# Query projection handed over in two halves, context transpose reordered, and bulk input loads moved later on the SP queue

A Trainium2 kernel in raw Bass, reviewed for correctness before it was run.

## The reference

~~~python
import numpy as np
import jax
import jax.numpy as jnp
def _softmax(x, axis=-1):
    return jax.nn.softmax(x, axis=axis)
def _gelu(x):
    return jax.nn.gelu(x, approximate=True)
def _silu(x):
    return jax.nn.silu(x)
def _sigmoid(x):
    return jax.nn.sigmoid(x)
def _layernorm(x, axis=-1, eps=1e-05):
    m = jnp.mean(x, axis=axis, keepdims=True)
    v = jnp.var(x, axis=axis, keepdims=True)
    return (x - m) / jnp.sqrt(v + eps)
def _scatter_add(tgt, idx, src, axis=0):
    return tgt.at[idx].add(src)
def _segment_sum(src, seg, n):
    return jax.ops.segment_sum(src, seg, n)
kernel_name = 'mk_xattn_ffn_d1_seqx_r2_4be80b'
def setup_inputs(seed: int=0):
    np.random.seed(seed)
    _w = jnp.asarray
    def _rec_inputs():
        import jax
        import jax.numpy as jnp
        _rk = jax.random.key(seed)
        x = -0.0002928 + 1 * jax.random.normal(jax.random.fold_in(_rk, 1), (2, 2048, 512), jnp.float32)
        _lenS = 2048 - jax.random.randint(jax.random.fold_in(_rk, 7), (2,), 0, max(1, 2048 // 4) + 1, jnp.int32)
        _lenS2 = 77 - jax.random.randint(jax.random.fold_in(_rk, 8), (2,), 0, max(1, 77 // 4) + 1, jnp.int32)
        _ctx_1024P = jax.random.normal(jax.random.fold_in(_rk, 11), (2, 16, 512), jnp.float32)
        _ctx_1024c = jax.random.dirichlet(jax.random.fold_in(_rk, 511), 0.3 * jnp.ones((16,), jnp.float32), (2, 77))
        _ctx_1024t = jnp.einsum('bsk,bkd->bsd', _ctx_1024c, _ctx_1024P)
        _ctx_1024t = _ctx_1024t * jax.lax.rsqrt(jnp.mean(jnp.square(_ctx_1024t)) + 1e-12) * 0.953939
        ctx_1024 = -1.39393e-06 + 0.999914 * (_ctx_1024t + 0.3 * jax.random.normal(jax.random.fold_in(_rk, 611), (2, 77, 512), jnp.float32))
        return (x, ctx_1024)
    x, ctx_1024 = _rec_inputs()
    def _L0_xattn_setup():
        import jax, jax.numpy as jnp
        import numpy as np
        D_MODEL = 512
        N_HEADS = 16
        D_K = D_MODEL // N_HEADS
        key = jax.random.key(seed)
        ks = jax.random.split(key, 11)
        B, L, S = (2, 1024, 1024)
        scale = 1.0 / np.sqrt(D_MODEL)
        return {'x_q': jax.random.normal(ks[0], (B, L, D_MODEL), jnp.float32), 'x_k': jax.random.normal(ks[1], (B, S, D_MODEL), jnp.float32), 'x_v': jax.random.normal(ks[2], (B, S, D_MODEL), jnp.float32), 'W_Q': jax.random.normal(ks[3], (D_MODEL, D_MODEL), jnp.float32) * scale, 'b_Q': jax.random.normal(ks[4], (D_MODEL,), jnp.float32) * 0.01, 'W_K': jax.random.normal(ks[5], (D_MODEL, D_MODEL), jnp.float32) * scale, 'b_K': jax.random.normal(ks[6], (D_MODEL,), jnp.float32) * 0.01, 'W_V': jax.random.normal(ks[7], (D_MODEL, D_MODEL), jnp.float32) * scale, 'b_V': jax.random.normal(ks[8], (D_MODEL,), jnp.float32) * 0.01, 'W_O': jax.random.normal(ks[9], (D_MODEL, D_MODEL), jnp.float32) * scale, 'b_O': jax.random.normal(ks[10], (D_MODEL,), jnp.float32) * 0.01}
    _L0_xattn_all = _L0_xattn_setup()
    _L0_xattn_in = {k: v for k, v in _L0_xattn_all.items() if k in ('W_Q', 'b_Q', 'W_K', 'b_K', 'W_V', 'b_V', 'W_O', 'b_O')}
    del _L0_xattn_all
    def _L0_ffn_setup():
        import jax, jax.numpy as jnp
        import numpy as np
        D_MODEL = 512
        DEPTH = 8
        M = 2 ** DEPTH
        N_INTERNAL = M - 1
        B, T = (8, 2048)
        def _leaf_probs(gate):
            BT = gate.shape[0]
            lp = jnp.ones((BT, M), dtype=gate.dtype)
            for level in range(DEPTH):
                n = 2 ** level
                half = M // (2 * n)
                g = gate[:, n - 1:2 * n - 1]
                f = jnp.stack([1.0 - g, g], axis=-1)
                f = jnp.broadcast_to(f[..., None], (BT, n, 2, half))
                lp = lp * f.reshape(BT, M)
            return lp
        key = jax.random.key(seed)
        ks = jax.random.split(key, 7)
        x = jax.random.normal(ks[0], (B, T, D_MODEL), dtype=jnp.float32)
        Wq = jax.random.normal(ks[1], (D_MODEL, D_MODEL), dtype=jnp.float32) * 0.02
        routers = jax.random.normal(ks[2], (N_INTERNAL, D_MODEL), dtype=jnp.float32) * 0.02
        leaf_keys = jax.random.normal(ks[3], (M, D_MODEL), dtype=jnp.float32) * 0.02
        leaf_values = jax.random.normal(ks[4], (M, D_MODEL), dtype=jnp.float32) * 0.02
        Wout_w = jax.random.normal(ks[5], (D_MODEL, D_MODEL), dtype=jnp.float32) * 0.02
        Wout_b = jax.random.normal(ks[6], (D_MODEL,), dtype=jnp.float32) * 0.02
        return {'x': x, 'Wq': Wq, 'routers': routers, 'leaf_keys': leaf_keys, 'leaf_values': leaf_values, 'Wout_w': Wout_w, 'Wout_b': Wout_b}
    _L0_ffn_all = _L0_ffn_setup()
    _L0_ffn_in = {k: v for k, v in _L0_ffn_all.items() if k in ('Wq', 'routers', 'leaf_keys', 'leaf_values', 'Wout_w', 'Wout_b')}
    del _L0_ffn_all
    return {'x': x, 'ctx_1024': ctx_1024, 'L0_xattn_W_Q': _L0_xattn_in['W_Q'], 'L0_xattn_b_Q': _L0_xattn_in['b_Q'], 'L0_xattn_W_K': _L0_xattn_in['W_K'], 'L0_xattn_b_K': _L0_xattn_in['b_K'], 'L0_xattn_W_V': _L0_xattn_in['W_V'], 'L0_xattn_b_V': _L0_xattn_in['b_V'], 'L0_xattn_W_O': _L0_xattn_in['W_O'], 'L0_xattn_b_O': _L0_xattn_in['b_O'], 'L0_ffn_Wq': _L0_ffn_in['Wq'], 'L0_ffn_routers': _L0_ffn_in['routers'], 'L0_ffn_leaf_keys': _L0_ffn_in['leaf_keys'], 'L0_ffn_leaf_values': _L0_ffn_in['leaf_values'], 'L0_ffn_Wout_w': _L0_ffn_in['Wout_w'], 'L0_ffn_Wout_b': _L0_ffn_in['Wout_b']}
def reference(x, ctx_1024, L0_xattn_W_Q, L0_xattn_b_Q, L0_xattn_W_K, L0_xattn_b_K, L0_xattn_W_V, L0_xattn_b_V, L0_xattn_W_O, L0_xattn_b_O, L0_ffn_Wq, L0_ffn_routers, L0_ffn_leaf_keys, L0_ffn_leaf_values, L0_ffn_Wout_w, L0_ffn_Wout_b):
    import jax
    import jax.numpy as jnp
    def _L0_xattn_ref(x_q, x_k, x_v, W_Q, b_Q, W_K, b_K, W_V, b_V, W_O, b_O):
        import jax, jax.numpy as jnp
        import numpy as np
        D_MODEL = 512
        N_HEADS = 16
        D_K = D_MODEL // N_HEADS
        B, L, _ = x_q.shape
        S = x_k.shape[1]
        H, dk = (N_HEADS, D_K)
        Q = (x_q @ W_Q + b_Q).reshape(B, L, H, dk).transpose(0, 2, 1, 3)
        K = (x_k @ W_K + b_K).reshape(B, S, H, dk).transpose(0, 2, 1, 3)
        V = (x_v @ W_V + b_V).reshape(B, S, H, dk).transpose(0, 2, 1, 3)
        scores = jnp.einsum('bhld,bhsd->bhls', Q, K) / jnp.sqrt(jnp.float32(dk))
        attn = jax.nn.softmax(scores, axis=-1)
        ctx = jnp.einsum('bhls,bhsd->bhld', attn, V)
        ctx = ctx.transpose(0, 2, 1, 3).reshape(B, L, H * dk)
        out = ctx @ W_O + b_O
        return out
    def _L0_ffn_ref(x, Wq, routers, leaf_keys, leaf_values, Wout_w, Wout_b):
        import jax, jax.numpy as jnp
        import numpy as np
        D_MODEL = 512
        DEPTH = 8
        M = 2 ** DEPTH
        N_INTERNAL = M - 1
        B, T = (8, 2048)
        def _leaf_probs(gate):
            BT = gate.shape[0]
            lp = jnp.ones((BT, M), dtype=gate.dtype)
            for level in range(DEPTH):
                n = 2 ** level
                half = M // (2 * n)
                g = gate[:, n - 1:2 * n - 1]
                f = jnp.stack([1.0 - g, g], axis=-1)
                f = jnp.broadcast_to(f[..., None], (BT, n, 2, half))
                lp = lp * f.reshape(BT, M)
            return lp
        Bv, Tv, d = x.shape
        q = jnp.einsum('btd,ed->bte', x, Wq)
        q_flat = q.reshape(Bv * Tv, d)
        gate = jax.nn.sigmoid(q_flat @ routers.T)
        leaf_prob = _leaf_probs(gate)
        ret = (leaf_prob @ leaf_values).reshape(Bv, Tv, d)
        return jnp.einsum('btd,ed->bte', ret, Wout_w) + Wout_b
    x = x + _L0_xattn_ref(_layernorm(x, axis=-1), ctx_1024, ctx_1024, L0_xattn_W_Q, L0_xattn_b_Q, L0_xattn_W_K, L0_xattn_b_K, L0_xattn_W_V, L0_xattn_b_V, L0_xattn_W_O, L0_xattn_b_O)
    x = x + _L0_ffn_ref(_layernorm(x, axis=-1), L0_ffn_Wq, L0_ffn_routers, L0_ffn_leaf_keys, L0_ffn_leaf_values, L0_ffn_Wout_w, L0_ffn_Wout_b)
    return x
_drawn_inputs = setup_inputs
def setup_inputs(seed=0):
    import zlib
    import numpy as np
    out = dict(_drawn_inputs(seed))
    spreads = {}
    factors = {'L0_xattn_b_Q': 8.0,
     'L0_xattn_b_K': 8.0,
     'L0_xattn_b_V': 6.784,
     'L0_xattn_b_O': 6.252,
     'L0_ffn_Wq': 8.0,
     'L0_ffn_routers': 8.0,
     'L0_ffn_leaf_values': 8.0,
     'L0_ffn_Wout_w': 8.0,
     'L0_ffn_Wout_b': 3.165}
    for name, (base, spread) in spreads.items():
        noise = np.random.default_rng([zlib.crc32(name.encode()), seed]).standard_normal(out[name].shape)
        drawn = base * np.exp(spread * noise) if base else spread * noise
        out[name] = jnp.asarray(drawn.astype(out[name].dtype))
    for name, factor in factors.items():
        out[name] = (out[name] * factor).astype(out[name].dtype)
    return out
~~~

## The kernel before

This version passed the check below.

Parts that the change does not touch are left out, as marked.

~~~python
from contextlib import ExitStack
import numpy as np
import concourse.bass as bass
from concourse import mybir
F32 = mybir.dt.float32
F16 = mybir.dt.float16
ALU = mybir.AluOpType
ACT = mybir.ActivationFunctionType
AX_X = mybir.AxisListType.X
RMAX = bass.bass_isa.ReduceOp.max
P = 128
B, L, S, D = 2, 2048, 77, 512
H, DK = 16, 32
KC = D // P
NT = B * L // P
TPB = NT // B
XQ = 4
NQ = NT // XQ
HG = P // DK
NG = H // HG
GS = HG * S
RC = 3
CR = -(-GS // RC)
VW = DK + 1
DEPTH = 8
M = 2 ** DEPTH
NI = M - 1
LC = M // P
NP = NT // 2
TARGET = 64.0
ROOT = 2.0 ** 15
EPS = 1e-5
PASSES = [(0, 0), (1, 0), (0, 1)]
def build(nc, x, ctxT, W_Q, b_Q, W_K, b_K, W_V, b_V, W_O, b_O, Wq, routersT, leafvT, WoutT, Wout_b,
          eye, eye16, ones_cols, out):
    ctx = ExitStack()
    with ctx:
        def sb(name, shape, dt=F32):
            return ctx.enter_context(nc.sbuf_tensor(name, shape, dt))
        def sem(name):
            return ctx.enter_context(nc.semaphore(name))
        xs = sb("xs", [P, NT * D])
        ident = sb("ident", [P, P])
        ident16 = sb("ident16", [P, P], F16)
# ... lines 45 to 48 left out
        fq_f = sb("fq_f", [P, KC, D])
        wout_f = sb("wout_f", [P, KC, D])
        rt_f = sb("rt_f", [P, KC, NI])
        lf_f = sb("lf_f", [P, KC, M])
        cT = sb("cT", [P, KC, B * S])
        bq_c = sb("bq_c", [P, KC])
# ... lines 55 to 101 left out
        bank = ctx.enter_context(nc.psum_tensor("bank", [P, 8, 512], F32))
        def tile_of_x(i):
            return xs[:, bass.ds(i * D, D)]
        small_in, bv_in, cT_in, wk_in, wq_in, wv_in, wo_in = (sem(n) for n in (
            "small_in", "bv_in", "cT_in", "wk_in", "wq_in", "wv_in", "wo_in"))
        fq_in, rt_in, wout_in, lf_in, bo_in, bout_in = (sem(n) for n in (
            "fq_in", "rt_in", "wout_in", "lf_in", "bo_in", "bout_in"))
        x_in = [sem(f"x_in{q}") for q in range(NQ)]
        x_here = sem("x_here")
        consts_set, pool_consts = sem("consts_set"), sem("pool_consts")
# ... lines 112 to 118 left out
        wo_scaled = sem("wo_scaled")
        bq_scaled, gf_done, dq_set = sem("bq_scaled"), sem("gf_done"), sem("dq_set")
        vd_zero, vd_ones, vd_in = sem("vd_zero"), sem("vd_ones"), sem("vd_in")
        kd_zero = sem("kd_zero")
        stats_done, aggr_done, veps_done, rstd_done, xn_done, xnh_done, xnl_done, xb_done = (sem(n) for n in (
            "stats_done", "aggr_done", "veps_done", "rstd_done", "xn_done", "xnh_done", "xnl_done", "xb_done"))
        xT_mm, xT_ready, q_mm, qf_done, qh_done, ql_done = (sem(n) for n in (
            "xT_mm", "xT_ready", "q_mm", "qf_done", "qh_done", "ql_done"))
        s_mm, max_done, sub_done, exp_done, pT_mm, pTh_done, pTl_done, pv_mm = (sem(n) for n in (
            "s_mm", "max_done", "sub_done", "exp_done", "pT_mm", "pTh_done", "pTl_done", "pv_mm"))
# ... lines 129 to 139 left out
        WQ_, K_, V_, WO_, G_, LV_ = range(6)
        DQ_EXP, DQ_OUT, DQ_TANH, DQ_MIX = range(4)
        x_v = x.rearrange("b (q p t) d -> (b q) p (t d)", p=P, t=XQ)
        out_v = out.rearrange("b (q p t) d -> (b q) p (t d)", p=P, t=XQ)
        def chunked(w):
            return w.rearrange("(c p) n -> p c n", p=P)
        def s_bank(n2):
            return bank[:, n2, 0:GS]
        def pT_bank(n2):
            return bank[0:CR, 2 + n2, 0:RC * P]
        def o_bank(half):
            return bank[:, 4 + half, 0:H // 2 * VW]
        tr_bank = bank[:, 6, :].bitcast(F16)
        qw_bank = bank[:, 7, :]
        def iterations_a(eng, body, body_b):
# ... lines 155 to 159 left out
            for par in range(2):
                body(TPB + par, par, 1, par)
            with eng.Fori(TPB // 2 + 1, NT // 2 - 1) as j:
                for par in range(2):
                    body(2 * j + par, par, 1, 1)
            for i in range(NT - 2, NT):
                body(i, i % 2, 1, 1)
            for j in range(-2, 0):
                body_b(j, j % 2, j // 2)
            for i in range(NT, NT + 2):
                body(i, i % 2, 1, 1)
            body_b(0, 0, 0)
        def has(i, *offs):
            return not isinstance(i, int) or all(0 <= i + o < NT for o in offs)
        def iterations_b(eng, body):
            for j in range(1, 4):
                body(j, j % 2, j // 2)
            with eng.Fori(2, NQ - 1) as q:
                for par in range(2):
                    body(2 * q + par, par, q)
            for j in range(NP - 2, NP + 3):
                body(j, j % 2, j // 2)
        def has_b(j, *offs):
            return not isinstance(j, int) or all(0 <= j + o < NP for o in offs)
        block = ctx.enter_context(nc.Block())
        @block.sync
        def _(sp):
            sp.dma_start(cT[:], chunked(ctxT)).then_inc(cT_in, 16)
            sp.dma_start(wk_f[:], chunked(W_K)).then_inc(wk_in, 16)
            sp.dma_start(wq_f[:], chunked(W_Q)).then_inc(wq_in, 16)
            sp.dma_start(wv_f[:], chunked(W_V)).then_inc(wv_in, 16)
            sp.dma_start(xs[:, 0:XQ * D], x_v[0]).then_inc(x_in[0], 16)
            sp.dma_start(wo_f[:], chunked(W_O)).then_inc(wo_in, 16)
            sp.dma_start(fq_f[:], chunked(Wq)).then_inc(fq_in, 16)
            sp.dma_start(rt_f[:], chunked(routersT)).then_inc(rt_in, 16)
            sp.dma_start(xs[:, XQ * D:2 * XQ * D], x_v[1]).then_inc(x_in[1], 16)
            sp.dma_start(wout_f[:], chunked(WoutT)).then_inc(wout_in, 16)
            sp.dma_start(lf_f[:], chunked(leafvT)).then_inc(lf_in, 16)
            for q in range(2, NQ):
                sp.dma_start(xs[:, q * XQ * D:(q + 1) * XQ * D], x_v[q]).then_inc(x_in[q], 16)
            sp.wait_ge(x_in[0], 16)
            sp.sem_inc(x_here, 1)
            sp.wait_ge(hi_set[V_], 1)
            sp.wait_ge(lo_set[V_], 1)
            sp.wait_ge(vd_ones, 1)
            for hh in range(HG):
                s0 = 0
                while s0 < S:
                    c, row = divmod(hh * S + s0, CR)
                    n = min(S - s0, CR - row)
                    sp.dma_start(vd[row:row + n, c, :, :, :, hh - c, 0:DK].rearrange("p b a g v -> p (b a) g v"),
                                 vh[s0:s0 + n, :, :, :].rearrange("p b a (g h v) -> p (b a) g h v", g=NG, h=HG)[:, :, :, hh, :]
                                 ).then_inc(vd_in, 16)
                    s0 += n
            for q in range(1, NQ):
                sp.wait_ge(x_in[q], 16)
                sp.sem_inc(x_here, 1)
            def body(j, par, q):
                if has_b(j, -3):
                    jq, jp = (q - 1, 0) if par else (q - 2, 1)
                    wait(sp, ob_done, j - 2)
                    sp.dma_start(out_v[jq, :, jp * 2 * D:(jp + 1) * 2 * D] if isinstance(jq, int)
                                 else out_v[bass.ds(jq, 1), :, jp * 2 * D:(jp + 1) * 2 * D].rearrange("o p d -> (o p) d"),
                                 ob[:, jp].rearrange("p t d -> p (t d)")).then_inc(stored[jp], 16)
            for j in range(-2, 1):
                body(j, j % 2, j // 2)
            iterations_b(sp, body)
            for par in range(2):
                sp.wait_ge(stored[par], 16 * (NP // 2))
        @block.tensor
        def _(pe):
            pe.wait_ge(cT_in, 16)
            pe.wait_ge(wk_in, 16)
            for m in range(KC):
                for k in range(KC):
                    mm = nc.tensor.matmul(bank[:, m // 2, (m % 2) * B * S:(m % 2 + 1) * B * S],
                                          wk_f[:, k, m * P:(m + 1) * P], cT[:, k, :], start=(k == 0), stop=(k == KC - 1))
            mm.then_inc(k_mm, 1)
            pe.wait_ge(wv_in, 16)
            for b in range(B):
                for k in range(KC):
                    mm = nc.tensor.matmul(bank[0:S, 2 + b, :], cT[:, k, b * S:(b + 1) * S], wv_f[:, k, :],
                                          start=(k == 0), stop=(k == KC - 1))
            mm.then_inc(v_mm, 1)
            pe.wait_ge(consts_set, 32)
            def gates(ms):
                pe.wait_ge(fq_in, 16)
                pe.wait_ge(rt_in, 16)
                for m in ms:
                    for k in range(KC):
                        mm = nc.tensor.matmul(bank[:, 4 + m // 2, (m % 2) * 256:(m % 2) * 256 + NI],
                                              fq_f[:, k, m * P:(m + 1) * P], rt_f[:, k, :], start=(k == 0), stop=(k == KC - 1))
                if ms[-1] == KC - 1:
                    mm.then_inc(g_mm, 1)
            def scores(i, g, par, b):
                n = 4 * i + g
# ... lines 256 to 258 left out
                for a, w in PASSES:
                    mm = nc.tensor.matmul(s_bank(n2(g)), qT[:, par, a, g, :], kd[:, b, w, g, :],
                                          start=(a == w == 0), stop=(w == 1))
                mm.then_inc(s_mm, 1)
            def n2(g):
                return g % 2
            def probs_T(i, g):
# ... lines 266 to 269 left out
                for c in range(RC):
                    mm = nc.tensor.transpose(pT_bank(n2(g))[:, c * P:(c + 1) * P], pr[:, n2(g), c * CR:(c + 1) * CR], ident[:])
                mm.then_inc(pT_mm, 1)
            def pv(i, g, b):
                n = 4 * i + g
                wait(pe, pTh_done, n + 1)
                wait(pe, pTl_done, n + 1)
                if g % 2 == 0:
                    wait(pe, cx_done, 2 * i + g // 2 - 1)
                for c in range(RC):
                    at = ((g % 2) * HG + c) * VW
                    for a, w in PASSES:
                        mm = nc.tensor.matmul(
                            o_bank(g // 2)[:, at:at + 2 * VW], pT[0:CR, n2(g), a, c * P:(c + 1) * P],
                            vd[0:CR, c, b, w, g, :, :], start=(g % 2 == 0 and c == 0 and a == w == 0),
                            stop=(g % 2 == 1 and c == RC - 1 and w == 1), skip_group_check=True)
                mm.then_inc(pv_mm, 1)
            def x_T(i, par):
                wait(pe, xnh_done, i + 1)
                wait(pe, xnl_done, i + 1)
                wait(pe, cxT_ready, i - 2)
                for a in range(2):
                    for k in range(KC):
                        at = (a * KC + k) * P
                        mm = nc.tensor.transpose(tr_bank[:, at:at + P], xnh[:, 0, a, k * P:(k + 1) * P], ident16[:])
                mm.then_inc(xT_mm, 1)
            def q_chunks(i, ms):
                if ms[0] == 0:
                    wait(pe, xT_ready, i + 1)
                    wait(pe, x2_done, i - 2)
                for m in ms:
                    for n, (a, w) in enumerate(PASSES):
                        for k in range(KC):
                            at = (a * KC + k) * P
                            mm = nc.tensor.matmul(qw_bank[:, m * P:(m + 1) * P], wq_s[:, w, k, m * P:(m + 1) * P],
                                                  xT[:, 0, at:at + P], start=(n == k == 0), stop=(n == 2 and k == KC - 1))
                if ms[-1] == KC - 1:
                    mm.then_inc(q_mm, 1)
            def ctx_T(i):
                wait(pe, cxh_done, 2 * i + 2)
                wait(pe, cxl_done, 2 * i + 2)
                wait(pe, xT_ready, min(i + 3, NT) if isinstance(i, int) else i + 3)
                for a in range(2):
                    for k in range(KC):
                        at = (a * KC + k) * P
                        mm = nc.tensor.transpose(tr_bank[:, at:at + P], cxh[:, a, k * P:(k + 1) * P], ident16[:])
                mm.then_inc(cxT_mm, 1)
            def project(i, ks):
                if ks[0] == 0:
                    wait(pe, cxT_ready, i + 1)
                    wait(pe, qf_done, min(i + 3, NT) if isinstance(i, int) else i + 3)
                for k in ks:
                    for a, w in PASSES:
                        at = (a * KC + k) * P
                        mm = nc.tensor.matmul(qw_bank, cxT[:, at:at + P], wo_s[:, w, k, :],
                                              start=(k == a == w == 0), stop=(k == KC - 1 and w == 1))
                if ks[-1] == KC - 1:
                    mm.then_inc(wo_mm, 1)
            first = []
            def body(i, par, b, b_before):
                if isinstance(i, int) and i == 0:
                    gates([0, 1])
                for g in range(NG):
                    if has(i, 0):
                        if isinstance(i, int) and i in (0, TPB) and g == 0:
                            pe.wait_ge(lo_set[K_], HG * (b + 1))
                        if isinstance(i, int) and i == 0 and g == 0:
                            pe.wait_ge(kf_done, 1)
                            pe.wait_ge(vf_done, 1)
                        scores(i, g, par, b)
                    if g == 0 and has(i, -1):
                        probs_T(i - 1, 3)
                    if g > 0 and has(i, 0):
                        probs_T(i, g - 1)
                    if g < 2 and has(i, -1):
                        pv(i - 1, g + 2, b_before)
                    if g >= 2 and has(i, 0):
                        if isinstance(i, int) and i == 0 and g == 2:
                            pe.wait_ge(vd_ones, 1)
                            pe.wait_ge(vd_in, 16 * 6)
                            pe.wait_ge(gf_done, 1)
                        pv(i, g - 2, b)
                    if g < 2 and isinstance(i, int) and i == 0:
                        gates([2 + g])
                    if g == 0:
                        if has(i, -2):
                            project(i - 2, [2, 3])
                        if has(i, 1):
                            x_T(i + 1, 1 - par)
                    if g == 1 and has(i, 1):
                        if not first:
                            first.append(1)
                            pe.wait_ge(lo_set[WQ_], KC)
                        q_chunks(i + 1, [0, 1])
                    if g == 2:
                        if has(i, 1):
                            q_chunks(i + 1, [2, 3])
                        if has(i, -1):
                            ctx_T(i - 1)
                    if g == 3 and has(i, -1):
                        if isinstance(i, int) and i == 1:
                            pe.wait_ge(lo_set[WO_], KC)
                        project(i - 1, [0, 1])
            def leaf_values():
                pe.wait_ge(wout_in, 16)
                pe.wait_ge(lf_in, 16)
                pe.wait_ge(cxT_ready, NT)
                pe.wait_ge(x2_done, NT)
                for m in range(LC):
                    for k in range(KC):
                        mm = nc.tensor.matmul(bank[:, 6 + m, :], lf_f[:, k, m * P:(m + 1) * P], wout_f[:, k, :],
                                              start=(k == 0), stop=(k == KC - 1))
                mm.then_inc(lv_mm, 1)
            def body_b(j, par, q):
                if has_b(j, -2):
                    if isinstance(j, int) and j == 2:
                        pe.wait_ge(scaled[LV_], 1)
                    wait(pe, lph_done, j - 1)
                    wait(pe, lpl_done, j - 1)
                    wait(pe, lT_ready, j - 2)
                    for t in range(2):
                        for a in range(2):
                            for c in range(LC):
                                at = ((t * 2 + a) * LC + c) * P
                                mm = nc.tensor.transpose(tr_bank[:, at:at + P], lph[:, t, a, c * P:(c + 1) * P], ident16[:])
                    mm.then_inc(lT_mm, 1)
                if has_b(j, 0):
                    if isinstance(j, int) and j == 0:
                        pe.wait_ge(hi_set[G_], 1)
                        pe.wait_ge(lo_set[G_], 1)
                        pe.wait_ge(pTh_done, NG * NT)
                        pe.wait_ge(pTl_done, NG * NT)
                    wait(pe, b_xT_ready, j + 1)
                    wait(pe, th_done, j - 1)
                    for t in range(2):
                        for n, (a, w) in enumerate(PASSES):
                            for k in range(KC):
                                at = (a * KC + k) * P
                                mm = nc.tensor.matmul(bank[:, 2 + par, t * 256:t * 256 + NI], xT[:, t, at:at + P],
                                                      g_s[:, w, k, 0:NI], start=(n == k == 0), stop=(n == 2 and k == KC - 1))
                    mm.then_inc(lg_mm, 1)
                if has_b(j, 1):
                    if isinstance(j, int) and j == -1:
                        pe.wait_ge(sub_done, NG * NT)
                    wait(pe, b_xnh, j + 2)
                    wait(pe, b_xnl, j + 2)
                    wait(pe, b_xT_ready, j + 1)
                    for t in range(2):
                        for a in range(2):
                            for k in range(KC):
                                at = (a * KC + k) * P
                                mm = nc.tensor.transpose(bank[:, t, :].bitcast(F16)[:, at:at + P],
                                                         xnh[:, t, a, k * P:(k + 1) * P], ident16[:])
                    mm.then_inc(b_xT_mm, 1)
                if has_b(j, -2):
                    if isinstance(j, int) and j == 2:
# ... lines 426 to 429 left out
                    for t in range(2):
                        for c in range(LC):
                            for a, w in PASSES:
                                at = ((t * 2 + a) * LC + c) * P
                                mm = nc.tensor.matmul(bank[:, 4 + t, :], lT[:, at:at + P], lv_s[:, w, c, :],
                                                      start=(c == a == w == 0), stop=(c == LC - 1 and w == 1))
                    mm.then_inc(mix_mm, 1)
                if isinstance(j, int) and j == 0:
                    leaf_values()
# ... lines 439 to 441 left out
        def _(dve):
# ... lines 443 to 464 left out
            scale_of(WQ_, also=6)
            nc.vector.tensor_scalar(bq_c[:], bq_c[:], sc[:, WQ_:WQ_ + 1], None, ALU.mult).then_inc(bq_scaled, 1)
            for k in range(KC):
                dve.wait_ge(hi_set[WQ_], k + 1)
# ... lines 469 to 520 left out
            def x_quarter(i):
                return i // XQ + 1 if isinstance(i, int) else NQ
            def normalise(i):
                wait(dve, rstd_done, i + 1)
                wait(dve, xnl_done, i)
                nc.vector.tensor_scalar(xn[:, 0, :], tile_of_x(i), mv[:, 0, 0:1], rstd[:, 0:1], ALU.subtract,
                                        ALU.mult).then_inc(xn_done, 1)
            def max_sub(i, g):
                n = 4 * i + g
                sv = s_bank(g % 2).rearrange("p (h s) -> p h s", h=HG)
                wait(dve, s_mm, n + 1)
                nc.vector.tensor_reduce(mx[:, g % 2, :], sv, AX_X, ALU.max).then_inc(max_done, 1)
                wait(dve, max_done, n + 1)
                wait(dve, exp_done, n - 1)
                if g == 0 and has(i, 2):
                    wait(dve, stats_done, i + 3)
                nc.vector.tensor_tensor(df[:, g % 2, :].rearrange("p (h s) -> p h s", h=HG), sv,
                                        mx[:, g % 2, :].unsqueeze(2).to_broadcast([P, HG, S]), ALU.subtract).then_inc(sub_done, 1)
            def probs_low(i, g):
                n = 4 * i + g
                wait(dve, pTh_done, n + 1)
                nc.vector.tensor_tensor(pT[0:CR, g % 2, 1, :], pT_bank(g % 2), pT[0:CR, g % 2, 0, :],
                                        ALU.subtract).then_inc(pTl_done, 1)
            def context(i, half):
                n = 2 * i + half
                o = o_bank(half).rearrange("p (h v) -> p h v", v=VW)
                wait(dve, pv_mm, 2 * n + 2)
                nc.vector.reciprocal(rden[:, half, :], o[:, :, DK]).then_inc(rden_done, 1)
                wait(dve, rden_done, n + 1)
                wait(dve, cxl_done, n - 1)
                nc.vector.tensor_tensor(cx[:, half * (D // 2):(half + 1) * (D // 2)].rearrange("p (h v) -> p h v", v=DK),
                                        o[:, :, 0:DK], rden[:, half, :].unsqueeze(2).to_broadcast([P, H // 2, DK]),
                                        ALU.mult).then_inc(cx_done, 1)
            def q_high(i, par):
                wait(dve, qf_done, i + 1)
                wait(dve, s_mm, 4 * (i - 1))
                nc.vector.tensor_copy(qT[:, par, 0], qf).then_inc(qh_done, 1)
            def residual(i):
                wait(dve, wo_mm, i + 1)
                wait(dve, xb_done, i + 1)
                nc.vector.scalar_tensor_tensor(tile_of_x(i), qw_bank, dq[:, DQ_OUT:DQ_OUT + 1], tile_of_x(i),
                                               ALU.mult, ALU.add).then_inc(x2_done, 1)
            def body(i, par, b, b_before):
                for g in range(NG):
                    if isinstance(i, int) and i == -2 and g == 1:
                        keys_max()
                    if isinstance(i, int) and i == -2 and g == 3:
                        keys_scale()
                    if isinstance(i, int) and i == -1 and g == 1:
                        keys_low(0)
                    if isinstance(i, int) and i == -1 and g == 3:
                        values()
                    if isinstance(i, int) and i == 0 and g == 2:
                        output_weights_scale()
                    if g == 0 and has(i, 2):
                        stats(i + 2, par)
                    if g == 1 and has(i, -2):
                        residual(i - 2)
                    if has(i, 0):
                        max_sub(i, g)
                    if g == 3 and has(i, 1):
                        q_high(i + 1, 1 - par)
                    if g == 0 and has(i, 2):
                        aggregate(i + 2)
                    if g == 0 and has(i, -1):
                        probs_low(i - 1, 3)
# ... lines 587 to 602 left out
            def leaf_values():
# ... lines 604 to 606 left out
                scale_of(LV_)
                nc.vector.tensor_scalar(wout_f[:, 0:LC, :], bank[:, 6:8, :], 1.0, None, ALU.mult).then_inc(scaled[LV_], 1)
                nc.vector.tensor_scalar(dq[:, DQ_MIX:DQ_MIX + 1], ar[:, LV_:LV_ + 1], 1.0 / ROOT, None,
                                        ALU.mult).then_inc(dq_set, 1)
                low_half(LV_, lv_s[:, 1], wout_f[:, 0:LC, :], lv_s[:, 0]).then_inc(lo_set[LV_], 1)
            def body_b(j, par, q):
                if has_b(j, 2):
# ... lines 614 to 627 left out
                if has_b(j, -3):
                    jq, jp = (q - 1, 0) if par else (q - 2, 1)
                    wait(dve, mix_mm, j - 2)
                    wait(dve, b_xb, j - 2)
# ... lines 632 to 636 left out
                if has_b(j, 2):
                    wait(dve, b_rstd, j + 3)
                    wait(dve, b_xnl, j + 2)
                    if isinstance(j, int) and j == -2:
                        dve.wait_ge(xnl_done, NT)
                    for t in range(2):
                        nc.vector.tensor_scalar(xn[:, t, :], tile_of_x(2 * j + 4 + t), mv[:, t, 0:1], rstd[:, t:t + 1],
# ... lines 644 to 660 left out
        def _(act):
# ... lines 662 to 664 left out
            act.dma_start(bv_r, b_V.partition_broadcast(S)).then_inc(bv_in, 16)
            act.dma_start(ident[:], eye).then_inc(consts_set, 16)
            act.dma_start(oc[:], ones_cols).then_inc(bv_in, 16)
            act.dma_start(bo_r[:], b_O.partition_broadcast(P)).then_inc(bo_in, 16)
            act.dma_start(bout_r[:], Wout_b.partition_broadcast(P)).then_inc(bout_in, 16)
            def high_half(c, to, of, rows=P):
                act.wait_ge(scale_set[c], 1)
                return nc.scalar.activation(to, of, ACT.Copy, scale=sc[0:rows, c:c + 1])
            act.wait_ge(pool_consts, 2)
            nc.scalar.activation(dq[:, 7:8], mhalf[:, 0:1], ACT.Exp)
            for k in range(KC):
                high_half(WQ_, wq_s[:, 0, k, :], wq_f[:, k, :]).then_inc(hi_set[WQ_], 1)
            act.wait_ge(small_in, 16 * 2)
            act.wait_ge(k_mm, 1)
            for m in range(KC):
                last = nc.scalar.activation(kf[:, m, :], bank[:, m // 2, (m % 2) * B * S:(m % 2 + 1) * B * S],
                                            ACT.Identity, bias=bk_c[:, m:m + 1])
            last.then_inc(kf_done, 1)
            def keys(b):
                act.wait_ge(kd_zero, 1)
                act.wait_ge(scale_set[K_], 1)
                for r in range(HG):
                    rows = slice(r * DK, (r + 1) * DK)
                    nc.scalar.activation(kd[rows, b, 0, :, r * S:(r + 1) * S], kf[rows, :, b * S:(b + 1) * S], ACT.Copy,
                                         scale=sc[rows, K_:K_ + 1]).then_inc(hi_set[K_], 1)
            def x_high(i):
                wait(act, xn_done, i + 1)
                wait(act, xT_mm, i)
                nc.scalar.activation(xnh[:, 0, 0, :], xn[:, 0, :], ACT.Copy).then_inc(xnh_done, 1)
            def x_T_out(i):
                wait(act, xT_mm, i + 1)
                wait(act, q_mm, i)
                nc.scalar.activation(xT[:, 0, :].bitcast(F32), tr_bank.bitcast(F32), ACT.Copy).then_inc(xT_ready, 1)
            def q_bias(i):
                wait(act, q_mm, i + 1)
                wait(act, ql_done, 2 * i)
                for m in range(KC):
                    last = nc.scalar.activation(qf[:, m, :], qw_bank[:, m * P:(m + 1) * P], ACT.Identity, bias=bq_c[:, m:m + 1])
                last.then_inc(qf_done, 1)
            def exp(i, g):
                n = 4 * i + g
                wait(act, sub_done, n + 1)
                wait(act, pT_mm, n - 1)
                nc.scalar.activation(pr[:, g % 2, 0:GS], df[:, g % 2, :], ACT.Exp, scale=dq[:, DQ_EXP:DQ_EXP + 1]).then_inc(exp_done, 1)
            def probs_high(i, g):
                n = 4 * i + g
                wait(act, pT_mm, n + 1)
                wait(act, pv_mm, n - 1)
                nc.scalar.activation(pT[0:CR, g % 2, 0, :], pT_bank(g % 2), ACT.Copy).then_inc(pTh_done, 1)
            def ctx_high(i, half):
                cols = slice(half * (D // 2), (half + 1) * (D // 2))
                wait(act, cx_done, 2 * i + half + 1)
                wait(act, cxT_mm, i)
                nc.scalar.activation(cxh[:, 0, cols], cx[:, cols], ACT.Copy).then_inc(cxh_done, 1)
            def ctx_T_out(i):
                wait(act, cxT_mm, i + 1)
                wait(act, wo_mm, i)
                nc.scalar.activation(cxT.bitcast(F32), tr_bank.bitcast(F32), ACT.Copy).then_inc(cxT_ready, 1)
            def output_weights(k):
                high_half(WO_, wo_f[:, k, :], wo_f[:, k, :]).then_inc(wo_scaled, 1)
                act.wait_ge(wo_scaled, k + 1)
                nc.scalar.activation(wo_s[:, 0, k, :], wo_f[:, k, :], ACT.Copy).then_inc(hi_set[WO_], 1)
            def body(i, par, b, b_before):
                if isinstance(i, int) and i == -1:
                    keys(0)
                for g in range(NG):
                    if isinstance(i, int) and i == -1 and g == 2:
                        high_half(V_, vh[:, :, 0, :], vf[:], rows=S).then_inc(hi_set[V_], 1)
                    if isinstance(i, int) and i == 0 and g == 2:
                        act.wait_ge(g_mm, 1)
                        nc.scalar.activation(gf, bank[:, 4:6, :].rearrange("p a (m n) -> p (a m) n", m=2)[:, :, 0:NI],
                                             ACT.Copy).then_inc(gf_done, 1)
                    if g == 0 and has(i, -1):
                        ctx_high(i - 1, 0)
                    if g == 1 and has(i, 1):
                        x_T_out(i + 1)
                    if g == 2 and has(i, -1):
                        ctx_high(i - 1, 1)
                    if g == 3 and has(i, 1):
                        if isinstance(i, int) and i == -1:
                            act.wait_ge(bq_scaled, 1)
                        q_bias(i + 1)
                    if g == 3 and has(i, -1):
                        ctx_T_out(i - 1)
                    if g == 0 and has(i, -1):
                        probs_high(i - 1, 3)
                    if g > 0 and has(i, 0):
                        probs_high(i, g - 1)
                    if has(i, 0):
                        exp(i, g)
                    if g == 3 and has(i, 2):
                        x_high(i + 2)
                    if isinstance(i, int) and (i, g) in ((0, 2), (0, 3), (1, 0), (1, 1)):
                        output_weights(NG * i + g - 2)
                if isinstance(i, int) and i == 1:
                    keys(1)
                if isinstance(i, int) and i == TPB + 1:
                    high_half(G_, g_s[:, 0, :, 0:NI], gf).then_inc(hi_set[G_], 1)
            def body_b(j, par, q):
                if has_b(j, -2):
                    wait(act, lT_mm, j - 1)
                    wait(act, mix_mm, j - 2)
                    nc.scalar.activation(lT.bitcast(F32), bank[:, 6, :], ACT.Copy).then_inc(lT_ready, 1)
                if has_b(j, -1):
                    wait(act, lvl_done, DEPTH * j)
                    wait(act, lT_mm, j - 1)
                    nc.scalar.activation(lph[:, :, 0, :], lp[1], ACT.Copy).then_inc(lph_done, 1)
                if has_b(j, 0):
                    wait(act, lg_mm, j + 1)
                    wait(act, fr_done, 2 * j)
                    nc.scalar.activation(th, bank[:, 2 + par, :].rearrange("p (t n) -> p t n", t=2)[:, :, 0:NI], ACT.Tanh,
                                         scale=dq[:, DQ_TANH:DQ_TANH + 1]).then_inc(th_done, 1)
                    wait(act, th_done, j + 1)
                    wait(act, lvl_done, DEPTH * j)
                    nc.scalar.activation(fr[:, :, 0, :], th, ACT.Copy, bias=0.5, scale=-0.5).then_inc(fr_done, 1)
                    nc.scalar.activation(fr[:, :, 1, :], th, ACT.Copy, bias=0.5, scale=0.5).then_inc(fr_done, 1)
# ... lines 781 to 788 left out
                if isinstance(j, int) and j == 0:
                    act.wait_ge(scaled[LV_], 1)
                    high_half(LV_, lv_s[:, 0], wout_f[:, 0:LC, :]).then_inc(hi_set[LV_], 1)
            iterations_a(act, body, body_b)
            iterations_b(act, body_b)
        @block.gpsimd
        def _(pool):
# ... lines 796 to 822 left out
            def q_low(i, par):
                wait(pool, qh_done, i + 1)
                for h in range(2):
                    ms = slice(h * KC // 2, (h + 1) * KC // 2)
                    nc.gpsimd.tensor_tensor(qT[:, par, 1, ms], qf[:, ms], qT[:, par, 0, ms], ALU.subtract).then_inc(ql_done, 1)
            def x_low(i):
                wait(pool, xnh_done, i + 1)
                nc.gpsimd.tensor_tensor(xnh[:, 0, 1, :], xn[:, 0, :], xnh[:, 0, 0, :], ALU.subtract).then_inc(xnl_done, 1)
            def x_bias(i):
                wait(pool, xn_done, i + 1)
                nc.gpsimd.tensor_tensor(tile_of_x(i), tile_of_x(i), bo_r[:], ALU.add).then_inc(xb_done, 1)
            def ctx_low(i, half):
                cols = slice(half * (D // 2), (half + 1) * (D // 2))
                wait(pool, cxh_done, 2 * i + half + 1)
                nc.gpsimd.tensor_tensor(cxh[:, 1, cols], cx[:, cols], cxh[:, 0, cols], ALU.subtract).then_inc(cxl_done, 1)
            def body(i, par, b, b_before):
# ... lines 839 to 882 left out
def kernel(**inputs):
# ... lines 884 to 892 left out
    arrays = {
        "x": a["x"], "ctxT": a["ctx_1024"].reshape(B * S, D).T,
        "W_Q": a[p + "W_Q"], "b_Q": a[p + "b_Q"].reshape(KC, P).T, "W_K": a[p + "W_K"], "b_K": a[p + "b_K"].reshape(KC, P).T,
        "W_V": a[p + "W_V"], "b_V": a[p + "b_V"], "W_O": a[p + "W_O"], "b_O": a[p + "b_O"],
        "Wq": a[f + "Wq"], "routersT": a[f + "routers"].T, "leafvT": a[f + "leaf_values"].T,
        "WoutT": a[f + "Wout_w"].T, "Wout_b": a[f + "Wout_b"],
        "eye": np.eye(P, dtype=np.float32), "eye16": np.eye(P, dtype=np.float16), "ones_cols": ones_cols,
    }
    arrays = {k: np.ascontiguousarray(v) for k, v in arrays.items()}
    nc = bacc.Bacc("TRN2", target_bir_lowering=False, num_devices=1)
    args = {k: nc.dram_tensor(f"in_{k}", v.shape, mybir.dt.from_np(v.dtype), kind="ExternalInput").ap() for k, v in arrays.items()}
    out = nc.dram_tensor("out_x", (B, L, D), F32, kind="ExternalOutput").ap()
# ... lines 905 to 908 left out
~~~

## The change

The change shortens the critical path of the attention phase. The query projection signals after each pair of output chunks, so the scalar engine can add the bias to the first half while the tensor engine computes the second. The context transpose and its copy-out are placed earlier, ahead of the second half, so that the output projection can start sooner. On the SP queue the small scatter of V into `vd` now goes ahead of the large loads of x, `wout_f` and `lf_f`, which are not needed until later.

~~~diff
--- before.py
+++ after.py
@@ -192,12 +192,8 @@
             sp.dma_start(wo_f[:], chunked(W_O)).then_inc(wo_in, 16)
             sp.dma_start(fq_f[:], chunked(Wq)).then_inc(fq_in, 16)
             sp.dma_start(rt_f[:], chunked(routersT)).then_inc(rt_in, 16)
             sp.dma_start(xs[:, XQ * D:2 * XQ * D], x_v[1]).then_inc(x_in[1], 16)
-            sp.dma_start(wout_f[:], chunked(WoutT)).then_inc(wout_in, 16)
-            sp.dma_start(lf_f[:], chunked(leafvT)).then_inc(lf_in, 16)
-            for q in range(2, NQ):
-                sp.dma_start(xs[:, q * XQ * D:(q + 1) * XQ * D], x_v[q]).then_inc(x_in[q], 16)
             sp.wait_ge(x_in[0], 16)
             sp.sem_inc(x_here, 1)
             sp.wait_ge(hi_set[V_], 1)
             sp.wait_ge(lo_set[V_], 1)
@@ -210,8 +206,12 @@
                     sp.dma_start(vd[row:row + n, c, :, :, :, hh - c, 0:DK].rearrange("p b a g v -> p (b a) g v"),
                                  vh[s0:s0 + n, :, :, :].rearrange("p b a (g h v) -> p (b a) g h v", g=NG, h=HG)[:, :, :, hh, :]
                                  ).then_inc(vd_in, 16)
                     s0 += n
+            for q in range(2, NQ):
+                sp.dma_start(xs[:, q * XQ * D:(q + 1) * XQ * D], x_v[q]).then_inc(x_in[q], 16)
+            sp.dma_start(wout_f[:], chunked(WoutT)).then_inc(wout_in, 16)
+            sp.dma_start(lf_f[:], chunked(leafvT)).then_inc(lf_in, 16)
             for q in range(1, NQ):
                 sp.wait_ge(x_in[q], 16)
                 sp.sem_inc(x_here, 1)
             def body(j, par, q):
@@ -302,10 +302,9 @@
                         for k in range(KC):
                             at = (a * KC + k) * P
                             mm = nc.tensor.matmul(qw_bank[:, m * P:(m + 1) * P], wq_s[:, w, k, m * P:(m + 1) * P],
                                                   xT[:, 0, at:at + P], start=(n == k == 0), stop=(n == 2 and k == KC - 1))
-                if ms[-1] == KC - 1:
-                    mm.then_inc(q_mm, 1)
+                mm.then_inc(q_mm, 1)
             def ctx_T(i):
                 wait(pe, cxh_done, 2 * i + 2)
                 wait(pe, cxl_done, 2 * i + 2)
                 wait(pe, xT_ready, min(i + 3, NT) if isinstance(i, int) else i + 3)
@@ -316,9 +315,9 @@
                 mm.then_inc(cxT_mm, 1)
             def project(i, ks):
                 if ks[0] == 0:
                     wait(pe, cxT_ready, i + 1)
-                    wait(pe, qf_done, min(i + 3, NT) if isinstance(i, int) else i + 3)
+                    wait(pe, qf_done, 2 * min(i + 3, NT) if isinstance(i, int) else 2 * i + 6)
                 for k in ks:
                     for a, w in PASSES:
                         at = (a * KC + k) * P
                         mm = nc.tensor.matmul(qw_bank, cxT[:, at:at + P], wo_s[:, w, k, :],
@@ -361,12 +360,12 @@
                             first.append(1)
                             pe.wait_ge(lo_set[WQ_], KC)
                         q_chunks(i + 1, [0, 1])
                     if g == 2:
+                        if has(i, -1):
+                            ctx_T(i - 1)
                         if has(i, 1):
                             q_chunks(i + 1, [2, 3])
-                        if has(i, -1):
-                            ctx_T(i - 1)
                     if g == 3 and has(i, -1):
                         if isinstance(i, int) and i == 1:
                             pe.wait_ge(lo_set[WO_], KC)
                         project(i - 1, [0, 1])
@@ -551,9 +550,9 @@
                 nc.vector.tensor_tensor(cx[:, half * (D // 2):(half + 1) * (D // 2)].rearrange("p (h v) -> p h v", v=DK),
                                         o[:, :, 0:DK], rden[:, half, :].unsqueeze(2).to_broadcast([P, H // 2, DK]),
                                         ALU.mult).then_inc(cx_done, 1)
             def q_high(i, par):
-                wait(dve, qf_done, i + 1)
+                wait(dve, qf_done, 2 * i + 2)
                 wait(dve, s_mm, 4 * (i - 1))
                 nc.vector.tensor_copy(qT[:, par, 0], qf).then_inc(qh_done, 1)
             def residual(i):
                 wait(dve, wo_mm, i + 1)
@@ -692,14 +691,14 @@
                 wait(act, xT_mm, i)
                 nc.scalar.activation(xnh[:, 0, 0, :], xn[:, 0, :], ACT.Copy).then_inc(xnh_done, 1)
             def x_T_out(i):
                 wait(act, xT_mm, i + 1)
-                wait(act, q_mm, i)
+                wait(act, q_mm, 2 * i)
                 nc.scalar.activation(xT[:, 0, :].bitcast(F32), tr_bank.bitcast(F32), ACT.Copy).then_inc(xT_ready, 1)
-            def q_bias(i):
-                wait(act, q_mm, i + 1)
+            def q_bias(i, half):
+                wait(act, q_mm, 2 * i + half + 1)
                 wait(act, ql_done, 2 * i)
-                for m in range(KC):
+                for m in range(half * KC // 2, (half + 1) * KC // 2):
                     last = nc.scalar.activation(qf[:, m, :], qw_bank[:, m * P:(m + 1) * P], ACT.Identity, bias=bq_c[:, m:m + 1])
                 last.then_inc(qf_done, 1)
             def exp(i, g):
                 n = 4 * i + g
@@ -739,14 +738,14 @@
                     if g == 1 and has(i, 1):
                         x_T_out(i + 1)
                     if g == 2 and has(i, -1):
                         ctx_high(i - 1, 1)
-                    if g == 3 and has(i, 1):
-                        if isinstance(i, int) and i == -1:
-                            act.wait_ge(bq_scaled, 1)
-                        q_bias(i + 1)
                     if g == 3 and has(i, -1):
                         ctx_T_out(i - 1)
+                    if g >= 2 and has(i, 1):
+                        if isinstance(i, int) and i == -1 and g == 2:
+                            act.wait_ge(bq_scaled, 1)
+                        q_bias(i + 1, g - 2)
                     if g == 0 and has(i, -1):
                         probs_high(i - 1, 3)
                     if g > 0 and has(i, 0):
                         probs_high(i, g - 1)
~~~

## The check

The check is the build for the chip, then a run in the instruction-level simulator with its race detector on. The run must end, and the outputs must be finite and agree with the reference within bounds. The ways it can end:

A. it passes
B. a data race: two accesses to the same memory (SBUF, PSUM or DRAM) that nothing orders, a PSUM bank conflict among them
C. a semaphore race: a wait that different increments can meet, or an increment or clear that is not ordered with a wait and can change what the wait sees
D. deadlock or hang: instructions wait on each other for ever, whether the build finds the cycle, the simulator stops, or the run times out
E. NaN or inf turns up in an output or on the way
F. wrong values: finite, but they differ from the reference by more than the check allows
G. a read of memory that was never written or still holds another tile's data, or an access out of bounds
H. the build refuses the kernel: no space, an operand or instruction that the hardware rules do not allow, or a check of the builder such as low-precision accumulation
I. the chip stops the program with an error

## The review, before the run

**Counts of `q_mm`.** `q_chunks` now runs `mm.then_inc(q_mm, 1)` once per half, so tile i takes the count from 2i to 2i+2.
- `x_T_out(i)` waits for `2 * i`, which means both halves of tile i-1 have finished reading `xT`. Safe.
- `q_bias(i, half)` waits for `2 * i + half + 1`, which matches.

**Counts of `qf_done`.** It rises by two per tile.
- `q_high` waits for `2 * i + 2`.
- `project` waits for `2 * min(i + 3, NT)` or `2 * i + 6`, twice the old values. At the tail this is 64, which is reached.
- Each semaphore is raised by one engine in order, so no semaphore race appears.

**`qf` reuse.** Both halves wait for `ql_done >= 2 * i`. Both Pool reads of tile i-1 are then done. The DVE read is done too, because `q_low` waits for `qh_done`. Safe.

**Deadlock.** In trip i, PE runs `ctx_T(i-1)` before `q_chunks(i+1, [2,3])`.
- `ctx_T` needs `cxh_done` 2i from the first ACT operation of g=2. It needs `cxl_done` 2i from Pool, and `xT_ready` i+2 from ACT at g=1. None of the visible producers needs the second query half.
- ACT at g=3 runs `ctx_T_out(i-1)` and then `q_bias(i+1, 1)`. Their PE producers are both in g=2.
- `q_bias(i+1, 0)` at g=2 needs `ql_done` 2i+2, which the later scores of tile i need as well.
- The Pool order is hidden. A cycle would need `q_low(i+1)` ahead of `ctx_low(i-1, 1)` there, which is unlikely.

**SP queue.** Loads of x quarters 2 and up, `wout_f` and `lf_f` now sit behind the waits on `hi_set[V_]`, `lo_set[V_]` and `vd_ones`. V needs, among others, ctx, `W_V` and the early tiles, and none of the loads that were moved. Quarters 0 and 1, `fq_f` and `rt_f` are still issued first. The `x_here` increments for quarters 1 and up already followed the `vd` copies. Safe.

**`tr_bank` (bank 6).** `x_T` waits for `cxT_ready` and `ctx_T` waits for `xT_ready`, so PE writes and ACT reads still alternate. Safe.

**`qw_bank` (bank 7).** This place deserves the least trust. `q_chunks` writes `qw_bank[:, m * P:(m + 1) * P]`: columns 0–255 for the first half and 256–511 for the second. Both halves lie in one 2 KiB bank on all 128 partitions.

Before, `q_bias` waited for all four chunks, and the next PE writer, `project`, waited for `qf_done`. Bank 7 therefore had one engine at a time. Now `q_bias(i+1, 0)` needs only `q_mm >= 2i+3`, after which PE is free to write the second half. `q_chunks` waits only under `if ms[0] == 0`, so `[2, 3]` has no wait of its own.

The other PE waits in g=2 do not supply the order:
- `ctx_T(i-1)` needs `ctx_high(i-1, 1)`, which ACT issues just before `q_bias(i+1, 0)`.
- `probs_T(i, 1)` and `pv(i, 0)` depend on ACT's work at g=1.
- No wait reaches past the first `q_bias` half.

In steady trips the Pool `ctx_low` and eight transposes probably delay PE beyond the two short activations. That is timing, not ordering. In trips -1 and 0 `has(i, -1)` is false, so there is not even a `ctx_T`. In trip -1, PE goes from the first 24 matmuls straight into the next 24 while ACT may be released by `q_mm = 1`.

The bytes read and written are disjoint, so values would come out right if only bytes counted. The Trainium skill's page "PSUM — Partial Sum Buffer" says a TensorE write and a ScalarE read in one bank and quadrant collide even at different columns. It advises guarding with semaphores by bank. The second half's `start` matmul also clears written-bits over the whole bank.

**Written-bits and numerics.** Accumulation groups in bank 7 remain sequential on PE, and the clearing keeps data. The arithmetic is unchanged. No shape, dtype or space changes.

The remaining doubt is whether the detector works by bank or by byte, and by order or by actual overlap.

Chances: A 20%, B 70%, C 1%, D 4%, E 0%, F 2%, G 1%, H 1%, I 1%.

Forecast: B

## The result

The version failed with a data race.

~~~text
PsumBankConflict: PSUM bank conflict (core 0): Activation READ(bank) and the earlier PE WRITE(bank) both use PSUM bank 7, partitions 0-31, and nothing orders them: the earlier instruction is PE instruction #80 and engine Activation is only synchronized with PE instructions through #56. Two engines may not access one 2048-byte PSUM bank within the same 32-partition quadrant at the same time, reads included and whether or not their bytes overlap (here partitions 0-127 on PE and 0-127 on Activation): the bank is one single-ported RAM per partition and the hardware does not arbitrate. On trn2 the NEFF runs to completion and NRT reports TRAINIUM_NC_ERROR_TYPE_PSUM_COLLISION (NRT_EXEC_COMPLETED_WITH_ERR, code 1004), a colliding read can return corrupted data and a colliding Activation or DVE write is mostly dropped; measured for every pairing of a PE write, an Activation read or write and a DVE read or write in one block, clean across quadrants and across banks. Order the two with a semaphore wait, or put them on different banks. (neuron-cc's scheduler fences such pairs, in a pass concourse does not run; Tile serializes the accesses to each PSUM bank.)
Prior Instruction I-228 :  PE Matmult out=[dt.float32@bank_set+3968:[[4096, 128], [1, 128]]] in=[dt.float16@xT_set+384:[[2048, 128], [1, 128]], dt.float16@wq_s_set+3968:[[4096, 128], [1, 128]]] start_tensor_calc=False stop_tensor_calc=True tile_size=(128, 128) tile_position=(0, 0)  update:S[q_mm]++1
Current Instruction I-3939 : ACT Activation wait:S[q_mm]>=1 out=[dt.float32@cT_set:[[616, 128], [1, 128]]] in=[dt.float32@bank_set+3584:[[4096, 128], [1, 128]], dt.float32@bq_c_set:[[4, 128], [1, 1]], 1, 0] func=ActivationFunctionType.Identity 
~~~

## The repair

A later version passed the same check. Against the failing version:

~~~diff
--- before.py
+++ after.py
@@ -297,32 +297,33 @@
                 if ms[0] == 0:
                     wait(pe, xT_ready, i + 1)
                     wait(pe, x2_done, i - 2)
                 for m in ms:
                     for n, (a, w) in enumerate(PASSES):
                         for k in range(KC):
                             at = (a * KC + k) * P
                             mm = nc.tensor.matmul(qw_bank[:, m * P:(m + 1) * P], wq_s[:, w, k, m * P:(m + 1) * P],
                                                   xT[:, 0, at:at + P], start=(n == k == 0), stop=(n == 2 and k == KC - 1))
-                mm.then_inc(q_mm, 1)
+                if ms[-1] == KC - 1:
+                    mm.then_inc(q_mm, 1)
             def ctx_T(i):
                 wait(pe, cxh_done, 2 * i + 2)
                 wait(pe, cxl_done, 2 * i + 2)
                 wait(pe, xT_ready, min(i + 3, NT) if isinstance(i, int) else i + 3)
                 for a in range(2):
                     for k in range(KC):
                         at = (a * KC + k) * P
                         mm = nc.tensor.transpose(tr_bank[:, at:at + P], cxh[:, a, k * P:(k + 1) * P], ident16[:])
                 mm.then_inc(cxT_mm, 1)
             def project(i, ks):
                 if ks[0] == 0:
                     wait(pe, cxT_ready, i + 1)
-                    wait(pe, qf_done, 2 * min(i + 3, NT) if isinstance(i, int) else 2 * i + 6)
+                    wait(pe, qf_done, min(i + 3, NT) if isinstance(i, int) else i + 3)
                 for k in ks:
                     for a, w in PASSES:
                         at = (a * KC + k) * P
                         mm = nc.tensor.matmul(qw_bank, cxT[:, at:at + P], wo_s[:, w, k, :],
                                               start=(k == a == w == 0), stop=(k == KC - 1 and w == 1))
                 if ks[-1] == KC - 1:
                     mm.then_inc(wo_mm, 1)
             first = []
             def body(i, par, b, b_before):
@@ -545,19 +546,19 @@
                 o = o_bank(half).rearrange("p (h v) -> p h v", v=VW)
                 wait(dve, pv_mm, 2 * n + 2)
                 nc.vector.reciprocal(rden[:, half, :], o[:, :, DK]).then_inc(rden_done, 1)
                 wait(dve, rden_done, n + 1)
                 wait(dve, cxl_done, n - 1)
                 nc.vector.tensor_tensor(cx[:, half * (D // 2):(half + 1) * (D // 2)].rearrange("p (h v) -> p h v", v=DK),
                                         o[:, :, 0:DK], rden[:, half, :].unsqueeze(2).to_broadcast([P, H // 2, DK]),
                                         ALU.mult).then_inc(cx_done, 1)
             def q_high(i, par):
-                wait(dve, qf_done, 2 * i + 2)
+                wait(dve, qf_done, i + 1)
                 wait(dve, s_mm, 4 * (i - 1))
                 nc.vector.tensor_copy(qT[:, par, 0], qf).then_inc(qh_done, 1)
             def residual(i):
                 wait(dve, wo_mm, i + 1)
                 wait(dve, xb_done, i + 1)
                 nc.vector.scalar_tensor_tensor(tile_of_x(i), qw_bank, dq[:, DQ_OUT:DQ_OUT + 1], tile_of_x(i),
                                                ALU.mult, ALU.add).then_inc(x2_done, 1)
             def body(i, par, b, b_before):
                 for g in range(NG):
@@ -686,24 +687,24 @@
                     rows = slice(r * DK, (r + 1) * DK)
                     nc.scalar.activation(kd[rows, b, 0, :, r * S:(r + 1) * S], kf[rows, :, b * S:(b + 1) * S], ACT.Copy,
                                          scale=sc[rows, K_:K_ + 1]).then_inc(hi_set[K_], 1)
             def x_high(i):
                 wait(act, xn_done, i + 1)
                 wait(act, xT_mm, i)
                 nc.scalar.activation(xnh[:, 0, 0, :], xn[:, 0, :], ACT.Copy).then_inc(xnh_done, 1)
             def x_T_out(i):
                 wait(act, xT_mm, i + 1)
-                wait(act, q_mm, 2 * i)
+                wait(act, q_mm, i)
                 nc.scalar.activation(xT[:, 0, :].bitcast(F32), tr_bank.bitcast(F32), ACT.Copy).then_inc(xT_ready, 1)
-            def q_bias(i, half):
-                wait(act, q_mm, 2 * i + half + 1)
+            def q_bias(i):
+                wait(act, q_mm, i + 1)
                 wait(act, ql_done, 2 * i)
-                for m in range(half * KC // 2, (half + 1) * KC // 2):
+                for m in range(KC):
                     last = nc.scalar.activation(qf[:, m, :], qw_bank[:, m * P:(m + 1) * P], ACT.Identity, bias=bq_c[:, m:m + 1])
                 last.then_inc(qf_done, 1)
             def exp(i, g):
                 n = 4 * i + g
                 wait(act, sub_done, n + 1)
                 wait(act, pT_mm, n - 1)
                 nc.scalar.activation(pr[:, g % 2, 0:GS], df[:, g % 2, :], ACT.Exp, scale=dq[:, DQ_EXP:DQ_EXP + 1]).then_inc(exp_done, 1)
             def probs_high(i, g):
                 n = 4 * i + g
@@ -735,22 +736,22 @@
                                              ACT.Copy).then_inc(gf_done, 1)
                     if g == 0 and has(i, -1):
                         ctx_high(i - 1, 0)
                     if g == 1 and has(i, 1):
                         x_T_out(i + 1)
                     if g == 2 and has(i, -1):
                         ctx_high(i - 1, 1)
                     if g == 3 and has(i, -1):
                         ctx_T_out(i - 1)
-                    if g >= 2 and has(i, 1):
-                        if isinstance(i, int) and i == -1 and g == 2:
+                    if g == 3 and has(i, 1):
+                        if isinstance(i, int) and i == -1:
                             act.wait_ge(bq_scaled, 1)
-                        q_bias(i + 1, g - 2)
+                        q_bias(i + 1)
                     if g == 0 and has(i, -1):
                         probs_high(i - 1, 3)
                     if g > 0 and has(i, 0):
                         probs_high(i, g - 1)
                     if has(i, 0):
                         exp(i, g)
                     if g == 3 and has(i, 2):
                         x_high(i + 2)
                     if isinstance(i, int) and (i, g) in ((0, 2), (0, 3), (1, 0), (1, 1)):
~~~

## Which parts matter

Each of these was run through the same check:

- only the part of the repair at lines 306 to 306 (from `mm.then_inc(q_mm, 1)`) of the failing version: deadlocked ("DeadlockException: Deadlock detected! / simulate(): machine quiescent with 24 timeline(s) still parked — deadlock: /   core 0 I-243: parked on DeviceAcquire { device: Engine { engine: PE, component: WAIT_STAGE }, role: OTHER, parts: DeviceParts { mask: 65535, mode: 0 } }")
- only the part of the repair at lines 319 to 319 (from `wait(pe, qf_done, 2 * min(i + 3, NT) if isinstance(i, int) else 2 * i `) of the failing version: failed with a data race, as before
- only the part of the repair at lines 554 to 554 (from `wait(dve, qf_done, 2 * i + 2)`) of the failing version: failed with a data race, as before
- the repair without its part at lines 306 to 306 (from `mm.then_inc(q_mm, 1)`) of the failing version: failed with a data race, as before
- the repair without its part at lines 319 to 319 (from `wait(pe, qf_done, 2 * min(i + 3, NT) if isinstance(i, int) else 2 * i `) of the failing version: deadlocked ("DeadlockException: Deadlock detected! / simulate(): machine quiescent with 20 timeline(s) still parked — deadlock: /   core 0 I-2860: parked on SemWait { wait: SyncWait { sync_type: semaphore, id: 179, ant_name: Some("s_mm"), wait_mode: sem_ge_reg, wait_value: None, wait_reg: Some("DVE_tmp_2857") }, receive_overhead_ns: 7 }")
- the repair without its part at lines 554 to 554 (from `wait(dve, qf_done, 2 * i + 2)`) of the failing version: deadlocked ("DeadlockException: Deadlock detected! / simulate(): machine quiescent with 23 timeline(s) still parked — deadlock: /   core 0 I-243: parked on DeviceAcquire { device: Engine { engine: PE, component: WAIT_STAGE }, role: OTHER, parts: DeviceParts { mask: 65535, mode: 0 } }")

## Why

**The fault.** All four query chunks of a tile go to `qw_bank`, which is `bank[:, 7, :]`. Chunks 0 and 1 fill columns 0–255 and chunks 2 and 3 fill columns 256–511 of one bank, on all 128 partitions. The change made PE signal after each pair, with an unconditional `mm.then_inc(q_mm, 1)`. It also made ACT start on the first pair, with `wait(act, q_mm, 2 * i + half + 1)`. PE's second pair has no wait for ACT's read of the first, because the waits in `q_chunks` stand under `if ms[0] == 0`. ACT's reads of the first pair and PE's writes of the second pair, both in bank 7, are then unordered, as the message shows for trip -1.

**How the message arises.** PE runs 16 matmuls for K and 8 for V. In trip -1 come the 8 transposes of `x_T(0)`. `q_chunks(0, [0, 1])` is 2 chunks × 3 passes × 4 k = 24 matmuls. That makes 56. `q_chunks(0, [2, 3])` is #57 to #80.

In trip -1 `has(i, 0)` and `has(i, -1)` are false, so nothing stands between the two halves on PE. `q_bias(0, 0)` waits for `q_mm` ≥ 1, which #56 raises. This is the tool's "only synchronized with PE instructions through #56".

The ACT read starts at offset 3584 = 7 × 512, which is chunk 0. The PE write is at 3968 = 3584 + 384, which is chunk 3. The columns are disjoint, but the bank and the quadrants are the same.

**What the repair does.** It restores one `q_mm` increment per tile and a single `q_bias(i)` that waits for `i + 1`. `q_bias(i)` then reads bank 7 only after chunk 3. The next PE writers are held as before: `project` by `qf_done`, and a tile's first chunks by the waits at `ms[0] == 0`. This orders the accesses, so it cures the fault. It gives up the overlap of bias and matmul.

**What the part runs decide.** The `q_mm` increment at line 306 is needed to remove the race.
- The rest of the repair without it still races. `q_mm` = 1 then still means half a tile.
- Alone it deadlocks. In ACT's trip -1, `q_bias(0, 1)` waits for `q_mm` ≥ 2 and stands before `x_high(1)`. In PE's trip 0, `x_T(1)` needs that `x_high(1)` and stands before `q_chunks(1, …)`, which would raise the second count. The tool does not name this wait; it follows from the printed code.

The two `qf_done` lines do not touch the race. Each alone fails as before. They are needed because `qf_done` again rises by one per tile.
- Without line 319, `project(0)` waits for 6. By then only tiles 0 to 2 can have been biased, so the count stops at 3. PE stops, and DVE is found parked on `s_mm`.
- Without line 554, `q_high(0)` waits for 2 where one increment is due. That run also deadlocked.

The changes to `x_T_out`, `q_bias` and its call site were not run apart. By count, `x_T_out(1)` left at `2 * i` would wait for `q_mm` ≥ 2, which `q_chunks(1, …)` cannot raise before `xT_ready` reaches 2.

The earlier place of `ctx_T` and `ctx_T_out` and the new order of loads on SP remain in the passing version, so they do not cause the fault by themselves.

**Not settled.** The message shows missing order. It does not show that the two accesses overlapped in time in that run. Whether later trips would also be reported was not run. Keeping the halves but placing them in different banks was not run either; the printed code gives each of banks 0 to 7 a use in this phase, so a bank would first have to be freed.

## On a chip

Yes, if the two accesses coincide: the Trainium skill's page "PSUM — Partial Sum Buffer" says a TensorE write and a ScalarE read on one bank and quadrant raise `PSUM_COLLISION` even at disjoint columns, and that a colliding read mostly returns wrong data. The code lets them coincide, since ACT is released at `q_mm` = 1 just as PE may begin the second half. No run on a chip is shown.

## The review in hindsight

The review forecast B and named the cause and the place. The deciding step was to read `q_chunks` and see that its waits stand under `if ms[0] == 0`, so that "`[2, 3]` has no wait of its own". It then looked for another wait on PE that would supply the order, and picked out trip -1, where none of the intervening calls is made. The failure is in that trip: the ACT read that the first group of 24 matmuls releases, against the last matmul of the second group.

It also kept apart bytes and banks: the columns are disjoint, yet the bank is shared. It left open whether the detector works by bank or by byte, and by order or by overlap. The message answers this: by bank and quadrant, "whether or not their bytes overlap", and on the ground that "nothing orders them".

Its checks of the counts of `q_mm` and `qf_done` hold up against the printed code; no run of the failing version got past the race to test them. By the printed code, all three deadlocks in the part runs come from mixing the old and new counts of these semaphores. The remark that in steady trips timing probably keeps PE behind the two activations was not tested.

## What to carry to other kernels

When a handover is split so that a consumer starts on one half while the producer fills the other, check whether both halves lie in one PSUM bank. The Trainium skill's PSUM page asks for order by bank and quadrant, so disjoint columns do not help; the tool's message asks for a semaphore wait between the two or for different banks. When the number of increments per tile changes, change every wait on that semaphore with it: the part runs that mixed old and new counts of `q_mm` or `qf_done` deadlocked wherever no race was reported.
